# A change to a kernel

A Trainium2 kernel in raw Bass. Each change is traced through the code before it is run; then its result is given, and at the end why.

## The inputs

From the reference program:

~~~python
kernel_name = 'mk_gnn_resnorm_d1_gnn_r8_3a8f78'
_drawn_inputs = setup_inputs
def setup_inputs(seed: int=0):
    np.random.seed(seed)
    _w = jnp.asarray
    def _rec_inputs():
        import jax
        import jax.numpy as jnp
        _gk = jax.random.key(seed)
        x = -8.776e-05 + 1 * jax.random.normal(jax.random.fold_in(_gk, 1), (6250, 256), jnp.float32)
        _s = jax.random.randint(jax.random.fold_in(_gk, 2), (100000,), 0, 6250, jnp.int32)
        _d = jax.random.randint(jax.random.fold_in(_gk, 3), (100000,), 0, 6250, jnp.int32)
        _loop = jnp.arange(6250, dtype=jnp.int32)
        src = jnp.concatenate([_s, _d, _loop])
        dst = jnp.concatenate([_d, _s, _loop])
        _o = jnp.argsort(dst, stable=True)
        src = src[_o]
        dst = dst[_o]
        edge_type_16 = jax.random.randint(jax.random.fold_in(_gk, 12), (206250,), 0, 16, jnp.int32)
        edge_weight1 = jax.random.uniform(jax.random.fold_in(_gk, 13), (206250, 1), jnp.float32, 0.0, 0.999998)
        return (x, src, dst, edge_type_16, edge_weight1)
    x, src, dst, edge_type_16, edge_weight1 = _rec_inputs()
    def _L0_gnn_setup():
        import jax, jax.numpy as jnp
        import numpy as np
        N_NODES = 2500
        N_EDGES = 40000
        NUM_RELS = 16
        IN_FEAT = 256
        OUT_FEAT = 256
        key = jax.random.key(seed)
        k_h, k_w, k_n, k_s, k_d, k_r = jax.random.split(key, 6)
        h = jax.random.normal(k_h, (N_NODES, IN_FEAT), dtype=jnp.float32)
        weight = jax.random.normal(k_w, (NUM_RELS, IN_FEAT, OUT_FEAT), dtype=jnp.float32)
        norm = jax.random.uniform(k_n, (N_EDGES, 1), dtype=jnp.float32)
        src = jax.random.randint(k_s, (N_EDGES,), 0, N_NODES, dtype=jnp.int32)
        dst = jax.random.randint(k_d, (N_EDGES,), 0, N_NODES, dtype=jnp.int32)
        rel_type = jax.random.randint(k_r, (N_EDGES,), 0, NUM_RELS, dtype=jnp.int32)
        return {'h': h, 'weight': weight, 'norm': norm, 'src': src, 'dst': dst, 'rel_type': rel_type}
    _L0_gnn_all = _L0_gnn_setup()
    _L0_gnn_in = {k: v for k, v in _L0_gnn_all.items() if k in ('weight',)}
    del _L0_gnn_all
    return {'x': x, 'src': src, 'dst': dst, 'edge_type_16': edge_type_16, 'edge_weight1': edge_weight1, 'L0_gnn_weight': _L0_gnn_in['weight']}
def setup_inputs(seed=0):
    import zlib
    import numpy as np
    out = dict(_drawn_inputs(seed))
    spreads = {}
    factors = {}
    for name, (base, spread) in spreads.items():
        noise = np.random.default_rng([zlib.crc32(name.encode()), seed]).standard_normal(out[name].shape)
        drawn = base * np.exp(spread * noise) if base else spread * noise
        out[name] = jnp.asarray(drawn.astype(out[name].dtype))
    for name, factor in factors.items():
        out[name] = (out[name] * factor).astype(out[name].dtype)
    return out
~~~

## The kernel

This version passes the check below. Parts that the changes do not touch are left out, as marked.

~~~python
from collections import namedtuple
from contextlib import ExitStack
from itertools import count
from math import ceil, sqrt
import concourse.bass as bass
from concourse import mybir
ALU = mybir.AluOpType
ACT = mybir.ActivationFunctionType
AX_X = mybir.AxisListType.X
F32 = mybir.dt.float32
F32R = mybir.dt.float32r
I32 = mybir.dt.int32
P = 128
EPS = 1e-5
SB = 128
UNIT = 1
SPREAD = 3.9
def windows(nodes, edges):
    degree = edges / nodes
    sigma = sqrt(degree)
    tiles = ceil((degree * SB + SPREAD * sigma * sqrt(SB)) / P)
    spans = []
    for b in range(0, SB, UNIT):
        first = degree * b - SPREAD * sigma * sqrt(b)
        last = degree * (b + UNIT) + SPREAD * sigma * sqrt(b + UNIT)
        spans.append((max(0, int(first // P)), min(tiles - 1, int(last // P))))
    found = []
# ... lines 28 to 31 left out
def part_windows(degree, nodes, tiles):
    sigma = sqrt(degree)
    found = []
    for j in range(tiles):
        hit = [b for b in range(nodes)
               if max(0, degree * b - SPREAD * sigma * sqrt(b)) // P <= j
               <= min(tiles - 1, (degree * (b + 1) + SPREAD * sigma * sqrt(b + 1) + P - 1) // P)]
        if hit:
            found.append((hit[0], hit[-1] + 1))
    return found
Step = namedtuple("Step", "row column first end parts")
def build(nc, x, src, dst, rel, norm, weight, out):
    N, F = x.shape
    E = src.shape[0]
    R = weight.shape[0]
    KH = F // P
    NB = ceil(N / SB)
    LAST = N - (NB - 1) * SB
    WIN = windows(N, E)
    CT = len(WIN)
    CE = CT * P
    GN = 512 // R
    GROUPS = SB // GN
    OPEN = 2
    RING = 11
    PARTS = ceil(N / GN)
    PT = 10
    BT = GROUPS * PT
    PART_EDGES = PT * P
    SHARED = 6
    DEGREE = E / N
    WMAX = max(end - first for first, end in WIN) * R
    FIRST_ENDS = (4, 9, 13, 17, 22, 26, 30, 34)
    SROW = 330
    SROWS = E // SROW
    SP = 125
    SC = SROWS // SP
    PACK = 125
    BOUNDS = PARTS - GROUPS
    HALF = BOUNDS // 2
    FIRST_AT, TOTAL_AT = 16, 212
    PAD_DST = 1 << 19
    assert FIRST_ENDS[-1] == CT - 1 <= BT - 1 and GROUPS % OPEN == 0 and PARTS == GROUPS * NB
    assert SROWS * SROW == E and SP * SC == SROWS and 2 * HALF == BOUNDS <= 192 and E % PACK == 0
    plan = [[Step(t, t, first, end, [(g, max(first, g * GN), min(end, (g + 1) * GN)) for g in range(GROUPS)
                                     if first < (g + 1) * GN and end > g * GN])
             for t, (first, end) in enumerate(WIN)]]
    for b in range(1, NB):
        steps = []
        for s in range(GROUPS):
            part, base = GROUPS * b + s, GN * s
            if part > GROUPS:
                steps.append(Step(PT * s, BT + s, base - SHARED, base, [(part - 1, base - SHARED, base)]))
            for j, (first, end) in enumerate(part_windows(DEGREE, min(GN, N - GN * part), PT)):
                steps.append(Step(PT * s + j, PT * s + j, base + first, base + end,
                                  [(part, base + first, base + end)]))
        plan.append(steps)
    LAST_TILES = len([1 for step in plan[NB - 1] if step.row >= BT - PT and step.column < BT])
    length = [len(steps) for steps in plan] + [BT, BT]
    start_of = [sum(length[:b]) for b in range(NB + 3)]
    flat = [(b, step) for b in range(NB) for step in plan[b]]
    opens, closes, row_done = {}, {}, {}
    for n, (b, step) in enumerate(flat):
        row_done[b, step.row] = n
        for part, _, _ in step.parts:
            opens.setdefault(part, n)
            closes[part] = n
    ends = [n for n, (b, step) in enumerate(flat)
            if (step.row in FIRST_ENDS if b == 0 else step.column >= BT or step.row % PT == 4) or n == len(flat) - 1]
    ends_before = [sum(1 for end in ends if end < n) for n in range(len(flat))]
    EVAC_LAG = 4
    HELPED = [b for b in range(4, NB - 1) if b % 3 == 1]
    HELPED_ROW = BT - PT + 6
    AT_ONCE = 8
    FETCH = (8, 40, 16, 40, 24)
    SLOTS = 3
    CONVERT, TURN, COPY, KEYS = range(4)
    FIRST_PREPARE = (14, 15, 16, 17)
    SECOND_PREPARE = (1, 2, 4, 6)
    PREPARE = (18, 21, 26, 31)
    AHEAD = 2
    SEEK_ROW, SEEK_GATHER, SEEK_EDGE, SEEK_TURN, SEEK_TABLE, SEEK_COUNTS, SEEK_COPY = 2, 8, 10, 9, 11, 12, 13
    WEIGHTS_AT = {12 + n * 23 // R: n for n in range(R)}
    WEIGHTS_BEFORE = 2
    SURE = 8
    CONFIRM = 3
    PRODUCT_FROM = 6
    NORM_AT = 10
    ENDED_AT, TOTAL_STEP, FLAG_AT = 12, 14, 18
    def products_at(b, t):
        if b == NB - 1:
            return 2 if PRODUCT_FROM <= t < PRODUCT_FROM + KH * R // 2 else 0
        def upto(t):
            return 0 if t < PRODUCT_FROM else ceil(KH * R * (t - PRODUCT_FROM + 1) / (length[b] - PRODUCT_FROM))
        return upto(t) - upto(t - 1)
    DIRECT = 4
    ET = 125
    NT = E // ET
    NR = 125
    NN = N // NR
    assert NT * ET == E and NN * NR == N and KH * P == F and ET <= P
    acc = nc.dram_tensor("acc", [N, F], F32, kind="Internal").ap()
    packed = nc.dram_tensor("packed", [4, E + PART_EDGES], I32, kind="Internal").ap()
    norm_i = norm.rearrange("e a -> (e a)").bitcast(I32)
    with ExitStack() as ctx:
        def sb(name, shape, dt=F32):
            return ctx.enter_context(nc.sbuf_tensor(name, shape, dt))
        fast = ExitStack()
        def sbf(name, shape, dt=F32):
            return fast.enter_context(nc.sbuf_tensor(name, shape, dt))
        def sem(name):
            return ctx.enter_context(nc.semaphore(name))
# ... lines 144 to 148 left out
        bound_col = sb("bound_col", [P, 2])
        sample_i = sb("sample_i", [P, SC], I32)
        sample = sb("sample", [P, SC])
        below = sb("below", [P, SC, BOUNDS])
        hit_row = sb("hit_row", [P, 2])
        hit_row_i = sb("hit_row_i", [P, 2], I32)
        hit_cnt = sb("hit_cnt", [P, 2])
        first_edge = sb("first_edge", [P, 2])
        first_i = sb("first_i", [1, BOUNDS], I32)
        tiles_row = sb("tiles_row", [1, BOUNDS])
        tiles_i = sb("tiles_i", [1, BOUNDS], I32)
        tiles_of = sb("tiles_of", [P, BOUNDS])
        ones_row = sb("ones_row", [1, P])
        pad_i = sb("pad_i", [64, 2, PART_EDGES // 64], I32)
        raw = sb("raw", [BT, 4, P], I32)
        raw_f = sb("raw_f", [BT, 3, P])
        meta = sb("meta", [P, SLOTS, 4, BT])
        idx = sb("idx", [P, SLOTS, BT], I32)
# ... lines 167 to 170 left out
        key_hit = sb("key_hit", [P, BT + GROUPS])
        tile_no = sb("tile_no", [P, PT])
        hits = sb("hits", [P, 1])
        total = sb("total", [P, 1])
        first_base = sb("first_base", [P, CT])
        first_width = sb("first_width", [P, CT])
        win_base = sb("win_base", [P, BT + GROUPS])
        win_width = sb("win_width", [P, BT + GROUPS])
        block_base = sb("block_base", [P, NB + 1])
        col_iota = sb("col_iota", [P, WMAX])
        rows = sb("rows", [P, BT, F])
        spread = sb("spread", [P, RING, WMAX])
        xr = sb("xr", [P, F])
        direct_idx = sb("direct_idx", [P, DIRECT], I32)
        z_rows = sb("z_rows", [P, 3, F])
        z, z_own, z_out = (z_rows[:, n, :] for n in range(3))
# ... lines 187 to 190 left out
        flag_f = sb("flag_f", [1, 1])
        flag_i = sb("flag_i", [1, 1], I32)
        w_raw = sb("w_raw", [P, 2, KH, F])
        w_parts = sbf("w_parts", [P, R, KH, 2, F], F32R)
# ... lines 195 to 197 left out
        w_sb = sb("w_sb", [P, R, KH, F])
        g_src = sb("g_src", [P, 1], I32)
        g_dst = sb("g_dst", [P, 1], I32)
        g_rel = sb("g_rel", [P, 1], I32)
        g_norm = sb("g_norm", [P, 1])
        g_dstf = sb("g_dstf", [P, 1])
# ... lines 204 to 211 left out
        g_eq = sb("g_eq", [P, P])
        g_dup = sb("g_dup", [P, P])
        g_ndup = sb("g_ndup", [P, 1])
        g_to = sb("g_to", [P, 1])
        g_toi = sb("g_toi", [P, 1], I32)
        n_stat = sb("n_stat", [P, 6])
        n_mv = sb("n_mv", [P, 2])
        n_std = sb("n_std", [P, 1])
        n_rstd = sb("n_rstd", [P, 1])
        n_out = sb("n_out", [P, F])
        ps_a = ctx.enter_context(nc.psum_tensor("ps_a", [P, OPEN, KH, GN * R], F32))
        ps_m = ctx.enter_context(nc.psum_tensor("ps_m", [P, 512], F32))
        ps_i = ctx.enter_context(nc.psum_tensor("ps_i", [P, 512], F32))
        ps_z = ctx.enter_context(nc.psum_tensor("ps_z", [P, 2, 512], F32))
        spare = rows[:, CT:BT, :].rearrange("p t f -> p (t f)")
        hit_dst = spare[:, 0:2 * SROW].bitcast(I32).rearrange("p (q e) -> p q e", q=2)
        bound_row, first_tile, first_near = (spare[:, n:n + BOUNDS]
                                             for n in range(2 * SROW, 2 * SROW + 3 * BOUNDS, BOUNDS))
        near_rows = below[:, 0:2, :].rearrange("p c b -> p (c b)")[:, 0:F]
        near_src = below[0:1, 2, 0:P].bitcast(I32)
        hit_cmp = z_rows.rearrange("p n f -> p (n f)")[:, 0:2 * SROW].rearrange("p (q e) -> p q e", q=2)
        ps_f = ps_m[:, 256:512]
        iota = ps_i[:, 0:WMAX]
        ps_t = ps_m[:, 0:KH * P].rearrange("p (k e) -> p k e", k=KH)
        ps_d = ps_z[:, 1, 0:P]
        ps_r = ps_a[:, :, 0, :]
        ps_s = ps_z[:, 0, 0:F]
        general_weights_in = sem("general_weights_in")
        constants_made = sem("constants_made")
        acc_filled = sem("acc_filled")
        general_started = sem("general_started")
        tile_edges_in = sem("tile_edges_in")
        src_rows_in = sem("src_rows_in")
        dst_rows_in = sem("dst_rows_in")
        messages_turned = sem("messages_turned")
        messages_copied = sem("messages_copied")
        relation_multiplied = sem("relation_multiplied")
        relation_added = sem("relation_added")
# ... lines 250 to 280 left out
        spreads_made = sem("spreads_made")
        tiles_summed = sem("tiles_summed")
        a_upper_made = sem("a_upper_made")
        products_made = sem("products_made")
# ... lines 285 to 290 left out
        rows_out = sem("rows_out")
        seek_steps = sem("seek_steps")
        flag_steps = sem("flag_steps")
        blocks_counted = sem("blocks_counted")
        count_ended = sem("count_ended")
        rstd_made = sem("rstd_made")
        key_steps = sem("key_steps")
        window_bases_made = sem("window_bases_made")
        window_widths_made = sem("window_widths_made")
        columns_made = sem("columns_made")
        optional_rows_in = sem("optional_rows_in")
        w_upper_made = sem("w_upper_made")
        w_lower_made = sem("w_lower_made")
        a_lower_made = sem("a_lower_made")
        rows_in = [sem(f"rows_in{n}") for n in range(GROUPS * SURE // 2)]
        late_in = [sem(f"late_in{s}") for s in range(GROUPS)]
        near_src_in = sem("near_src_in")
        near_rows_in = [sem(f"near_rows_in{n}") for n in range(2)]
        weights_in = [sem(f"weights_in{n}") for n in range(2)]
        block = ctx.enter_context(nc.Block())
        G = slice(0, ET)
        def wait(eng, s, b, per, more):
            if b * per + more > 0:
                eng.wait_ge(s, b * per + more)
        def blocks(eng, one):
            for k in range(NB + 2):
                one(k, k < NB, 1 <= k <= NB, 2 <= k)
        def signals(n):
            return ends_before[n] + 1 if n >= 0 else 0
        def prepared(b, t, step):
            if b == 0:
                return [1] if t == FIRST_PREPARE[step] else []
            found = [2] if b == 1 and t == SECOND_PREPARE[step] else []
            if t == PREPARE[step] and 3 <= b + AHEAD < NB:
                found.append(b + AHEAD)
            return found
        evacuated_at = {}
        for part, n in closes.items():
            evacuated_at.setdefault(n, []).append(part)
        def columns(b):
            return CT if b == 0 else BT
        def own_tiles(b):
            return [step.row for step in plan[b] if step.column < BT and not helped(b, step.row)]
        def helped(b, row):
            return b in HELPED and row == HELPED_ROW
        def pair(row):
            return row // PT * (SURE // 2) + row % PT // 2
        def is_late(b, row):
            return row % PT >= SURE or (b == 0 and row == CT - 1)
        upto, so_far = {}, {}
        for b in range(NB):
            for row in own_tiles(b):
                if not is_late(b, row):
                    so_far[pair(row)] = so_far.get(pair(row), 0) + 16
            for row in own_tiles(b):
                upto[b, row] = so_far.get(pair(row), 0)
        def arrives(b, row):
            return late_in[row // PT] if is_late(b, row) else rows_in[pair(row)]
        def arrival(b, row):
            if is_late(b, row):
                return late_in[row // PT], 16 if row == CT - 1 else 32
            return rows_in[pair(row)], upto[b, row]
        def fast_sync(sp):
            def load_edges(b):
                for s in range(GROUPS):
                    n = GROUPS * (b - 1) + s
                    first = sp.value_load(first_i[0:1, n:n + 1], min_val=0, max_val=E)
                    sp.dma_start(raw[PT * s:PT * s + PT, :, :],
                                 packed[:, bass.ds(first, PART_EDGES)].rearrange("a (j p) -> j a p", p=P)).then_inc(
                                     edges_in, 16)
            def open_tile(b):
                if b > HELPED[0]:
                    sp.wait_ge(tiles_summed, signals(row_done[b - 3, HELPED_ROW]))
                n = GROUPS * b - 1
                first = sp.value_load(first_i[0:1, n:n + 1], min_val=0, max_val=E)
                sp.dma_start(near_src[:, :], packed[0:1, bass.ds(first + HELPED_ROW % PT * P, P)]).then_inc(
                    near_src_in, 16)
                sp.wait_ge(near_src_in, 16 * (HELPED.index(b) + 1))
            def fetch_rows(b, chunk):
                tile = next((h for h in HELPED if h - 3 <= b < h), None)
                stage = {(-3, 1): 0, (-2, 0): 1, (-2, 1): 2, (-1, 0): 3, (-1, 1): 4}.get((b - tile, chunk)) if tile else None
                if stage is None:
                    return
                if stage == 0:
                    open_tile(tile)
                for p in range(sum(FETCH[:stage]), sum(FETCH[:stage + 1]), AT_ONCE):
                    _, found = nc.values_load_multi_w_load_instructions(
                        near_src[0:1, p:p + AT_ONCE], engines=[mybir.EngineType.SP], min_val=0, max_val=N - 1)
                    for q, row in enumerate(found):
                        sp.dma_start(near_rows[p + q:p + q + 1, :], x[bass.ds(row, 1), :]).then_inc(
                            near_rows_in[HELPED.index(tile) % 2], 16)
            def raw_left(b):
                sp.wait_ge(edges_converted, b)
                sp.wait_ge(edges_turned, b)
            def load_weights(n):
                if n >= 2:
                    sp.wait_ge(w_lower_made, n - 1)
                sp.dma_start(w_raw[:, n % 2, :, :], weight[n, :, :].rearrange("(k p) n -> p k n", p=P)).then_inc(
                    weights_in[n % 2], 16)
            sp.dma_start(direct_idx[:, :], src[0:DIRECT * P].rearrange("(j p) -> p j", p=P),
                         allow_slow_non_contiguous=True).then_inc(direct_idx_in, 16)
            for a, v in enumerate((src, dst, rel, norm_i)):
                sp.dma_start(raw[0:CT, a, :], v[0:CE].rearrange("(j p) -> j p", p=P)).then_inc(edges_in, 16)
            sp.dma_start(sample_i[0:SP, :], dst.rearrange("(p c e) -> p c e", c=SC, e=SROW)[:, :, 0],
                         allow_slow_non_contiguous=True).then_inc(samples_in, 16)
            sp.dma_start(xr[:, :], x[0:SB, :]).then_inc(own_rows_in, 16)
# ... lines 397 to 407 left out
            load_edges(3)
            for b in range(1, NB):
                if b + 3 < NB:
                    raw_left(b + 3)
                    load_edges(b + 3)
                fetch_rows(b, 0)
                sp.wait_ge(rows_normalised, b)
                rows_of = min(SB, N - b * SB)
                sp.dma_start(out[(b - 1) * SB:b * SB, :], z_out[:, :]).then_inc(rows_out, 16)
                sp.dma_start(xr[0:rows_of, :], x[b * SB:b * SB + rows_of, :]).then_inc(own_rows_in, 16)
                fetch_rows(b, 1)
            sp.wait_ge(rows_normalised, NB)
            EVEN = LAST // 16 * 16
            sp.dma_start(out[(NB - 1) * SB:N - LAST + EVEN, :], z_out[0:EVEN, :]).then_inc(rows_out, 16)
            sp.dma_start(out[N - LAST + EVEN:N, :], z_out[EVEN:LAST, :]).then_inc(rows_out, 16)
            flag = uncounted(sp)
            sp.wait_ge(rows_out, (NB + 1) * 16)
            return flag
        def fast_pool(pool):
            pool.memset(ident[:, :], 0.0).then_inc(constants_made, 1)
# ... lines 428 to 432 left out
            pool.affine_select(out=ident[:, :], in_=ident[:, :], compare_op=ALU.not_equal, fill=1.0,
                               base=0, pattern=[[-1, P]], channel_multiplier=1).then_inc(constants_made, 1)
            pool.iota(tile_no[:, :], [[1, PT]], base=0, channel_multiplier=0,
                      allow_small_or_imprecise_dtypes=True).then_inc(constants_made, 1)
            pool.memset(pad_i[:, 0, :], 0).then_inc(padding_made, 1)
# ... lines 438 to 445 left out
            def gather(b, row, arrived):
                index = direct_idx[:, row:row + 1] if b == 0 and row < DIRECT else idx[:, b % SLOTS, row:row + 1]
                pool.indirect_dma_start(rows[:, row, :], None, x,
                                        bass.IndirectOffsetOnAxis(ap=index, axis=0)).then_inc(arrived, 16)
            def confirm(s):
                pool.wait_ge(late_in[s], gathered[s])
                pool.sem_inc(optional_rows_in, 1)
            def buffers_left(b, row):
                used = [row_done[b - 1, r] for r in range(row, row + 5) if (b - 1, r) in row_done]
                if used:
                    pool.wait_ge(tiles_summed, signals(max(used)))
            def gather_first():
                pool.wait_ge(direct_idx_in, 16)
# ... lines 459 to 493 left out
        def fast_vector(dve):
            seek_step = count(1)
            key_step = count(1)
            def done(ins):
                ins.then_inc(seek_steps, 1)
                dve.wait_ge(seek_steps, next(seek_step))
            def seek_samples():
                dve.wait_ge(samples_in, 16)
                done(dve.tensor_copy(sample[0:SP, :], sample_i[0:SP, :]))
                for c in range(SC):
                    dve.tensor_scalar(below[0:SP, c, :], bound_row[0:SP, :], sample[0:SP, c:c + 1], None,
                                      ALU.is_gt).then_inc(samples_compared, 1)
            B = slice(0, HALF)
            def seek_row():
                dve.wait_ge(samples_counted, 1)
                done(dve.tensor_scalar(hit_row[B, :], ps_f[B, 0:2], -1.0, 0.0, ALU.add, ALU.max))
                dve.tensor_copy(hit_row_i[B, :], hit_row[B, :]).then_inc(hit_row_made, 1)
            def seek_edge():
                dve.wait_ge(hit_row_in, 32)
                for q in range(2):
                    done(dve.tensor_scalar(hit_cmp[B, q, :], hit_dst[B, q, :], bound_col[B, q:q + 1], None, ALU.is_lt))
                    done(dve.reduce_sum(hit_cnt[B, q:q + 1], hit_cmp[B, q, :], axis=AX_X))
                dve.scalar_tensor_tensor(out=first_edge[B, :], in0=hit_row[B, :], scalar=float(SROW),
                                         in1=hit_cnt[B, :], op0=ALU.mult, op1=ALU.add).then_inc(first_edge_made, 1)
            def seek_table():
# ... lines 519 to 522 left out
                done(dve.tensor_scalar(first_near[0:1, :], first_tile[0:1, :], float(-(1 << 23)), None, ALU.add))
                dve.tensor_scalar(first_i[0:1, :], first_near[0:1, :], float(P), None, ALU.mult).then_inc(
                    first_edges_ready, 1)
                done(dve.tensor_tensor(tiles_row[0:1, 0:BOUNDS - 1], first_near[0:1, 1:BOUNDS],
# ... lines 527 to 530 left out
            def seek_copy():
                later = sorted({step.column: step for step in plan[2]}.items())
                for column, step in later:
                    dve.memset(win_base[:, column:column + 1], float(step.first * R - 1)).then_inc(window_bases_made, 1)
                    dve.memset(win_width[:, column:column + 1], float((step.end - step.first) * R)).then_inc(
                        window_bases_made, 1)
                dve.wait_ge(window_bases_made, len(first_runs) + 3 + 2 * len(later))
                dve.wait_ge(tile_counts_spread, 1)
                dve.tensor_copy(tiles_of[:, :], ps_f[:, FIRST_AT:FIRST_AT + BOUNDS]).then_inc(tile_counts_copied, 1)
            def key_done(ins):
                ins.then_inc(key_steps, 1)
                dve.wait_ge(key_steps, next(key_step))
            def count_keys(upto, width, k):
                key_done(dve.tensor_tensor(key_in[:, 0:upto], key[:, k, 0:upto], width[:, :], ALU.is_le))
                key_done(dve.scalar_tensor_tensor(out=key_hit[:, 0:upto], in0=key[:, k, 0:upto], scalar=1.0,
                                                  in1=key_in[:, 0:upto], op0=ALU.is_ge, op1=ALU.mult))
                key_done(dve.reduce_sum(hits[:, :], key_hit[:, 0:upto], axis=AX_X))
                dve.tensor_tensor(total[:, :], total[:, :], hits[:, :], ALU.add).then_inc(blocks_counted, 1)
            def first_keys():
                dve.wait_ge(edges_copied, 1)
                m = meta[:, 0, :, 0:CT]
                dve.tensor_copy(idx[:, 0, 0:CT], m[:, 0, :]).then_inc(keys_made, 1)
                key_done(dve.scalar_tensor_tensor(out=key_a[:, 0:CT], in0=m[:, 1, :], scalar=float(R), in1=m[:, 2, :],
                                                  op0=ALU.mult, op1=ALU.add))
                key_done(dve.scalar_tensor_tensor(out=key[:, 0, 0:CT], in0=key_a[:, 0:CT], scalar=block_base[:, 0:1],
                                                  in1=first_base[:, :], op0=ALU.subtract, op1=ALU.subtract))
                count_keys(CT, first_width, 0)
# ... lines 558 to 580 left out
            def normalise(b):
# ... lines 582 to 594 left out
                dve.tensor_scalar(z_out[:, :], z[:, :], z_mv[:, 0:1], z_rstd[:, :],
                                  ALU.subtract, ALU.mult).then_inc(rows_normalised, 1)
            def lower_part(part):
                b, g = part // GROUPS, part % GROUPS
                for h in range(KH):
                    dve.wait_ge(a_upper_made, KH * part + h + 1)
                    nodes = min(GN, N - GN * part)
                    at_g = slice(g * GN, g * GN + nodes)
                    dve.tensor_tensor(a_lo[:, b % 2, h, :, at_g],
                                      ps_a[:, g % OPEN, h, 0:nodes * R].rearrange("p (n r) -> p r n", r=R),
                                      a_hi[:, b % 2, h, :, at_g].bitcast(F32), ALU.subtract).then_inc(
                                          a_lower_made, 1)
            def tile_block(b, sums, products, rows_):
                for t in range(length[b]):
                    n = start_of[b] + t
                    if b == NB - 2 and t == ENDED_AT:
                        dve.wait_ge(blocks_counted, NB)
                        dve.sem_inc(count_ended, 1)
                    if b == NB - 2 and t == FLAG_AT:
                        dve.wait_ge(flag_steps, 1)
                        dve.tensor_scalar(flag_f[:, :], ps_f[0:1, TOTAL_AT:TOTAL_AT + 1], float(E), None,
                                          ALU.not_equal).then_inc(flag_steps, 1)
                        dve.wait_ge(flag_steps, 2)
                        dve.tensor_copy(flag_i[:, :], flag_f[:, :]).then_inc(flag_steps, 1)
                    if sums:
                        if b == 0 and t in WEIGHTS_AT:
                            w = WEIGHTS_AT[t]
                            dve.wait_ge(w_upper_made, w + 1)
                            dve.tensor_tensor(w_parts[:, w, :, 1, :], w_raw[:, w % 2, :, :],
                                              w_parts[:, w, :, 0, :].bitcast(F32), ALU.subtract).then_inc(w_lower_made, 1)
                        for ahead in prepared(b, t, KEYS):
                            keys(ahead)
                        if b == 0 and t in seek:
                            seek[t]()
                        step = plan[b][t]
                        width = (step.end - step.first) * R
                        if n >= RING:
                            dve.wait_ge(tiles_summed, signals(n - RING))
                        dve.tensor_scalar(spread[:, n % RING, 0:width], iota[:, 0:width],
                                          key[:, b % SLOTS, step.column:step.column + 1],
                                          meta[:, b % SLOTS, 3, step.row:step.row + 1],
                                          ALU.is_equal, ALU.mult).then_inc(spreads_made, 1)
                    for part in evacuated_at.get(n - EVAC_LAG - 1, ()):
                        lower_part(part)
                    if rows_ and t == NORM_AT:
                        normalise(b)
            first_runs = runs([step.first * R for step in plan[0]])
            for base, t0, t1 in first_runs:
                dve.memset(first_base[:, t0:t1], float(base - 1)).then_inc(window_bases_made, 1)
            dve.memset(spare[:, 2 * SROW + BOUNDS:], 0.0).then_inc(window_bases_made, 1)
            dve.memset(total[:, :], 0.0).then_inc(window_bases_made, 1)
            dve.memset(ones_row[:, :], 1.0).then_inc(window_bases_made, 1)
            dve.memset(ones[:, :], 1.0).then_inc(columns_made, 1)
            dve.memset(eps_col[:, :], EPS).then_inc(columns_made, 1)
            dve.wait_ge(window_bases_made, len(first_runs) + 3)
            dve.wait_ge(window_widths_made, len(runs([step.end - step.first for step in plan[0]])))
            dve.wait_ge(constants_made, 6)
            dve.tensor_copy(iota, col_iota[:, :]).then_inc(columns_made, 1)
# ... lines 653 to 657 left out
        def runs(values):
            starts = [n for n, v in enumerate(values) if n == 0 or v != values[n - 1]]
            return [(values[n], n, m) for n, m in zip(starts, starts[1:] + [len(values)])]
        def fast_scalar(act):
            def convert_edges(b):
                wait(act, edges_in, b, 64, 64)
                wait(act, edges_turned, b, 1, 0)
                C = columns(b)
                act.activation(raw_f[0:C, :, :], raw[0:C, 0:3, :], ACT.Copy).then_inc(edges_converted, 1)
            def copy_edges(b):
                k, C = b % SLOTS, columns(b)
                wait(act, edges_turned, b, 1, 1)
                if b >= SLOTS:
                    act.wait_ge(spreads_made, start_of[b - SLOTS + 1])
                act.activation(meta[:, k, :, 0:C], ps_m[:, 0:4 * C].rearrange("p (a t) -> p a t", a=4),
                               ACT.Copy).then_inc(edges_copied, 1)
            def pack_edges():
                for a, v in enumerate((src, dst, rel, norm_i)):
                    act.dma_start(packed[a, 0:E].rearrange("(p e) -> p e", p=PACK),
                                  v.rearrange("(p e) -> p e", p=PACK)).then_inc(edges_packed, 16)
                act.wait_ge(padding_made, 2)
                for a in range(4):
                    act.dma_start(packed[a, E:E + PART_EDGES].rearrange("(p e) -> p e", p=64),
                                  pad_i[:, int(a == 1), :]).then_inc(edges_packed, 16)
            def evacuate(part):
                b, g = part // GROUPS, part % GROUPS
                act.wait_ge(tiles_summed, signals(closes[part]))
                if g == 0:
                    wait(act, products_made, b, 1, -1)
                nodes = min(GN, N - GN * part)
                for h in range(KH):
                    act.activation(a_hi[:, b % 2, h, :, g * GN:g * GN + nodes],
                                   ps_a[:, g % OPEN, h, 0:nodes * R].rearrange("p (n r) -> p r n", r=R),
                                   ACT.Copy).then_inc(a_upper_made, 1)
            def tile_block(b, sums, products, rows_):
                for t in range(length[b]):
                    if sums:
                        if b == 0 and t in WEIGHTS_AT:
                            n = WEIGHTS_AT[t]
                            act.wait_ge(weights_in[n % 2], 16 * (n // 2 + 1))
                            act.activation(w_parts[:, n, :, 0, :], w_raw[:, n % 2, :, :], ACT.Copy).then_inc(
                                w_upper_made, 1)
                        for ahead in prepared(b, t, CONVERT):
                            convert_edges(ahead)
                        for ahead in prepared(b, t, COPY):
                            copy_edges(ahead)
                    for part in evacuated_at.get(start_of[b] + t - EVAC_LAG, ()):
                        evacuate(part)
                    if rows_ and t == NORM_AT:
                        if b == 2:
                            act.wait_ge(columns_made, 2)
                        wait(act, variance_steps, b, 2, -2)
                        act.activation(z_std[:, :], z_mv[:, 1:2], ACT.Sqrt, bias=eps_col[:, :]).then_inc(
                            deviation_made, 1)
            convert_edges(0)
            copy_edges(0)
            pack_edges()
            blocks(act, tile_block)
        def fast_tensor(pe):
            def seek_count():
                pe.wait_ge(columns_made, 2)
                pe.wait_ge(edges_copied, 1)
                pe.wait_ge(samples_compared, SC)
                for q in range(2):
                    for c in range(SC):
                        ins = pe.matmul(ps_f[0:HALF, q:q + 1], below[0:SP, c, q * HALF:(q + 1) * HALF],
                                        ones[0:SP, :], start=c == 0, stop=c == SC - 1)
                ins.then_inc(samples_counted, 1)
            def seek_turn():
                pe.wait_ge(first_edge_made, 1)
                for q in range(2):
                    at_q = FIRST_AT + q * HALF
                    pe.transpose(ps_f[0:1, at_q:at_q + HALF], first_edge[0:HALF, q:q + 1],
                                 ident[0:HALF, 0:HALF]).then_inc(first_edge_turned, 1)
            def seek_counts():
                pe.wait_ge(tile_counts_made, 1)
                pe.matmul(ps_f[:, FIRST_AT:FIRST_AT + BOUNDS], ones_row[0:1, :], tiles_row[0:1, :],
                          start=True, stop=True).then_inc(tile_counts_spread, 1)
            def turn_edges(b):
                wait(pe, edges_converted, b, 1, 1)
                wait(pe, edges_copied, b, 1, 0)
                if b == 1:
                    pe.wait_ge(tile_counts_copied, 1)
                C = columns(b)
                for a in range(4):
                    v = raw_f[0:C, a, :] if a < 3 else raw[0:C, a, :].bitcast(F32)
                    ins = pe.transpose(ps_m[:, a * C:(a + 1) * C], v, ident[0:C, 0:C])
                ins.then_inc(edges_turned, 1)
# ... lines 746 to 759 left out
            def tile_block(b, sums, products, rows_):
                done, arrived = 0, set()
                for t in range(length[b]):
                    if sums:
                        n, step = start_of[b] + t, plan[b][t]
                        if b == NB - 2 and t == TOTAL_STEP:
                            pe.wait_ge(count_ended, 1)
                            pe.matmul(ps_f[0:1, TOTAL_AT:TOTAL_AT + 1], total[:, :], ones[:, :], start=True,
                                      stop=True).then_inc(flag_steps, 1)
                        for ahead in prepared(b, t, TURN):
                            turn_edges(ahead)
                        if b == 0 and t == SEEK_TURN:
                            seek_turn()
                        if b == 0 and t == SEEK_COUNTS:
                            seek_counts()
                        pe.wait_ge(spreads_made, n + 1)
                        if step.row not in arrived:
                            arrived.add(step.row)
                            if helped(b, step.row):
                                h = HELPED.index(b)
                                pe.wait_ge(near_rows_in[h % 2], 16 * P * (h // 2 + 1))
                            elif b == 0 or step.row % PT < SURE:
                                if arrival(b, step.row) not in arrived:
                                    arrived.add(arrival(b, step.row))
                                    pe.wait_ge(*arrival(b, step.row))
                            elif step.row % PT == SURE:
                                pe.wait_ge(optional_rows_in, GROUPS * (b - 1) + step.row // PT + 1)
                        for h in range(KH):
                            for part, begin, stop in step.parts:
                                if opens[part] == n and part >= OPEN:
                                    pe.wait_ge(a_lower_made, KH * (part - OPEN) + h + 1)
                            for part, begin, stop in step.parts:
                                g, zero = part % GROUPS, (part % GROUPS) * GN
                                if begin < 0:
                                    zero -= SB
                                ins = pe.matmul(
                                    ps_a[:, g % OPEN, h, (begin - zero) * R:(stop - zero) * R],
                                    (near_rows if helped(b, step.row) else rows[:, step.row, :])[:, h * P:(h + 1) * P],
                                    spread[:, n % RING, (begin - step.first) * R:(stop - step.first) * R],
                                    start=opens[part] == n, stop=False, skip_group_check=True)
                        if n in ends:
                            ins.then_inc(tiles_summed, 1)
                    if products:
                        for _ in range(products_at(b, t)):
                            product(b, done)
                            done += 1
            pe.wait_ge(constants_made, 4)
            turn_edges(0)
            seek_count()
            blocks(pe, tile_block)
        def uncounted(eng):
            eng.wait_ge(flag_steps, 3)
            return eng.value_load(flag_i[0:1, 0:1], min_val=0, max_val=1)
        def general_sync(sp):
            sp.dma_start(acc, x).then_inc(acc_filled, 16)
            sp.dma_start(w_sb[:, :, :, :], weight.rearrange("r (k p) n -> p r k n", p=P)).then_inc(
                general_weights_in, 16)
            sp.wait_ge(general_started, 1)
            sp.wait_ge(acc_filled, 16)
            with sp.Fori(0, NT) as i:
                sp.wait_ge(tile_ended, i + 1)
                sp.sem_inc(ticks, 1)
                at = bass.ds(i * ET, ET)
                sp.dma_start(g_src[G, :], src[at].rearrange("(p a) -> p a", a=1)).then_inc(tile_edges_in, 16)
                sp.dma_start(g_dst[G, :], dst[at].rearrange("(p a) -> p a", a=1)).then_inc(tile_edges_in, 16)
                sp.dma_start(g_rel[G, :], rel[at].rearrange("(p a) -> p a", a=1)).then_inc(tile_edges_in, 16)
                sp.dma_start(g_norm[G, :], norm[at, :]).then_inc(tile_edges_in, 16)
            sp.wait_ge(tile_ended, NT + 1)
            with sp.Fori(0, NN) as t:
                sp.dma_start(g_rows[0:NR, :], acc[bass.ds(t * NR, NR), :]).then_inc(norm_rows_in, 16)
                sp.wait_ge(norm_rows_made, t + 1)
                sp.sem_inc(ticks, 1)
                sp.dma_start(out[bass.ds(t * NR, NR), :], n_out[0:NR, :]).then_inc(norm_rows_stored, 16)
                sp.wait_ge(norm_rows_stored, t * 16 + 16)
                sp.sem_inc(ticks, 1)
        def general_pool(pool):
# ... lines 836 to 844 left out
            last_row = pool.to_reg(N - 1)
            with pool.Fori(0, NT) as i:
                pool.wait_ge(tile_edges_in, i * 64 + 64)
                pool.sem_inc(ticks, 1)
                pool.indirect_dma_start(g_rows[G, :], None, x, bass.IndirectOffsetOnAxis(ap=g_src[G, :], axis=0),
                                        bounds_check=last_row, oob_is_err=False).then_inc(src_rows_in, 16)
                pool.indirect_dma_start(g_cur[G, :], None, acc, bass.IndirectOffsetOnAxis(ap=g_dst[G, :], axis=0),
                                        bounds_check=last_row, oob_is_err=False).then_inc(dst_rows_in, 16)
                pool.wait_ge(rows_updated, i + 1)
# ... lines 854 to 858 left out
        def general_vector(dve):
# ... lines 860 to 862 left out
                def done(ins):
                    ins.then_inc(general_steps, 1)
# ... lines 865 to 897 left out
            L = slice(0, NR)
            with dve.Fori(0, NN) as t:
# ... lines 900 to 913 left out
                dve.sem_inc(norm_rows_made, 1)
        def general_scalar(act):
            with act.Fori(0, NT) as i:
                act.wait_ge(messages_turned, i * 3 + 2)
                act.activation(g_msgT[:, :, 0:ET], ps_t[:, :, 0:ET], ACT.Copy).then_inc(messages_copied, 1)
            with act.Fori(0, NN) as t:
                act.wait_ge(norm_variance_made, t + 1)
                act.activation(n_std[0:NR, :], n_mv[0:NR, 1:2], ACT.Sqrt, bias=eps_col[0:NR, :]).then_inc(
                    norm_deviation_made, 1)
        def general_tensor(pe):
# ... lines 924 to 941 left out
        def _(sp):
            flag = fast_sync(sp)
            with sp.If(flag == 1):
                general_sync(sp)
        @block.gpsimd
        def _(pool):
            fast_pool(pool)
            with pool.If(uncounted(pool) == 1):
                general_pool(pool)
        @block.vector
        def _(dve):
            fast_vector(dve)
            with dve.If(uncounted(dve) == 1):
                general_vector(dve)
        @block.scalar
        def _(act):
            fast_scalar(act)
            with act.If(uncounted(act) == 1):
                general_scalar(act)
        @block.tensor
        def _(pe):
            fast_tensor(pe)
            with pe.If(uncounted(pe) == 1):
                general_tensor(pe)
_INS = ["x", "src", "dst", "edge_type_16", "edge_weight1", "L0_gnn_weight"]
def kernel(**inputs):
# ... lines 968 to 972 left out
    for name in _INS:
        a = np.ascontiguousarray(inputs[name])
        arrays[f"in_{name}"] = a
        args.append(nc.dram_tensor(f"in_{name}", a.shape, mybir.dt.from_np(a.dtype), kind="ExternalInput").ap())
    out = nc.dram_tensor("out", inputs["x"].shape, F32, kind="ExternalOutput").ap()
# ... lines 978 to 980 left out
~~~

## The check

Each version is built for the chip and then run in the instruction-level simulator with its race detector on. The run must end, and the outputs must be finite and agree with the reference within bounds. A version can fail by a data race, a semaphore race, a deadlock, NaN or inf, wrong values, a read of memory that it has not written, or a refusal by the build. The simulator fills memory that was never written with NaN and refuses most reads of bytes that still belong to an earlier tile.

## Change 1, to the kernel above

~~~diff
--- before.py
+++ after.py
@@ -103,7 +103,10 @@
     HELPED = [b for b in range(4, NB - 1) if b % 3 == 1]
     HELPED_ROW = BT - PT + 6
     AT_ONCE = 8
-    FETCH = (8, 40, 16, 40, 24)
+    FETCH = (16, 32, 24, 32, 24)
+    EASED = [b for b in range(6, NB - 1) if b % 4 == 2]
+    EASED_ROW = BT - 2 * PT + 6
+    EASE = (12,) * 6 + (8,) * 7
     SLOTS = 3
     CONVERT, TURN, COPY, KEYS = range(4)
     FIRST_PREPARE = (14, 15, 16, 17)
@@ -227,8 +230,10 @@
         hit_dst = spare[:, 0:2 * SROW].bitcast(I32).rearrange("p (q e) -> p q e", q=2)
         bound_row, first_tile, first_near = (spare[:, n:n + BOUNDS]
                                              for n in range(2 * SROW, 2 * SROW + 3 * BOUNDS, BOUNDS))
-        near_rows = below[:, 0:2, :].rearrange("p c b -> p (c b)")[:, 0:F]
-        near_src = below[0:1, 2, 0:P].bitcast(I32)
+        unused = below[:, :, :].rearrange("p c b -> p (c b)")
+        near_rows, near_src = unused[:, 0:F], unused[0:1, 2 * F:2 * F + P].bitcast(I32)
+        NODE = "an edge's source is a node's number, as the row gathers take it too"
+        ease_rows, ease_src = unused[:, F:2 * F], unused[0:1, 2 * F + P:2 * F + 2 * P].bitcast(I32)
         hit_cmp = z_rows.rearrange("p n f -> p (n f)")[:, 0:2 * SROW].rearrange("p (q e) -> p q e", q=2)
         ps_f = ps_m[:, 256:512]
         iota = ps_i[:, 0:WMAX]
@@ -306,6 +311,8 @@
         late_in = [sem(f"late_in{s}") for s in range(GROUPS)]
         near_src_in = sem("near_src_in")
         near_rows_in = [sem(f"near_rows_in{n}") for n in range(2)]
+        ease_src_in = sem("ease_src_in")
+        ease_rows_in = [sem(f"ease_rows_in{n}") for n in range(2)]
         weights_in = [sem(f"weights_in{n}") for n in range(2)]
         block = ctx.enter_context(nc.Block())
         G = slice(0, ET)
@@ -330,9 +337,11 @@
         def columns(b):
             return CT if b == 0 else BT
         def own_tiles(b):
-            return [step.row for step in plan[b] if step.column < BT and not helped(b, step.row)]
+            return [step.row for step in plan[b] if step.column < BT and not helped(b, step.row) and not eased(b, step.row)]
         def helped(b, row):
             return b in HELPED and row == HELPED_ROW
+        def eased(b, row):
+            return b in EASED and row == EASED_ROW
         def pair(row):
             return row // PT * (SURE // 2) + row % PT // 2
         def is_late(b, row):
@@ -375,7 +384,8 @@
                     open_tile(tile)
                 for p in range(sum(FETCH[:stage]), sum(FETCH[:stage + 1]), AT_ONCE):
                     _, found = nc.values_load_multi_w_load_instructions(
-                        near_src[0:1, p:p + AT_ONCE], engines=[mybir.EngineType.SP], min_val=0, max_val=N - 1)
+                        near_src[0:1, p:p + AT_ONCE], engines=[mybir.EngineType.SP], min_val=0, max_val=N - 1,
+                        skip_runtime_bounds_check_because=NODE)
                     for q, row in enumerate(found):
                         sp.dma_start(near_rows[p + q:p + q + 1, :], x[bass.ds(row, 1), :]).then_inc(
                             near_rows_in[HELPED.index(tile) % 2], 16)
@@ -689,6 +699,31 @@
                     act.activation(a_hi[:, b % 2, h, :, g * GN:g * GN + nodes],
                                    ps_a[:, g % OPEN, h, 0:nodes * R].rearrange("p (n r) -> p r n", r=R),
                                    ACT.Copy).then_inc(a_upper_made, 1)
+            def open_tile(b):
+                if b > EASED[0]:
+                    act.wait_ge(tiles_summed, signals(row_done[b - 4, EASED_ROW]))
+                n = GROUPS * b - 2
+                first = act.value_load(first_i[0:1, n:n + 1], min_val=0, max_val=E)
+                act.dma_start(ease_src[:, :], packed[0:1, bass.ds(first + EASED_ROW % PT * P, P)]).then_inc(
+                    ease_src_in, 16)
+            def fetch_rows(part):
+                b = part // GROUPS
+                tile = next((h for h in EASED if h - 4 <= b < h and part >= GROUPS * (h - 4) + 2), None)
+                if tile is None:
+                    return
+                stage = part - GROUPS * (tile - 4) - 2
+                if stage == 0:
+                    open_tile(tile)
+                    return
+                if stage == 1:
+                    act.wait_ge(ease_src_in, 16 * (EASED.index(tile) + 1))
+                for p in range(sum(EASE[:stage - 1]), sum(EASE[:stage]), 4):
+                    _, found = nc.values_load_multi_w_load_instructions(
+                        ease_src[0:1, p:p + 4], engines=[mybir.EngineType.Activation], min_val=0, max_val=N - 1,
+                        skip_runtime_bounds_check_because=NODE)
+                    for q, row in enumerate(found):
+                        act.dma_start(ease_rows[p + q:p + q + 1, :], x[bass.ds(row, 1), :]).then_inc(
+                            ease_rows_in[EASED.index(tile) % 2], 16)
             def tile_block(b, sums, products, rows_):
                 for t in range(length[b]):
                     if sums:
@@ -703,6 +738,7 @@
                             copy_edges(ahead)
                     for part in evacuated_at.get(start_of[b] + t - EVAC_LAG, ()):
                         evacuate(part)
+                        fetch_rows(part)
                     if rows_ and t == NORM_AT:
                         if b == 2:
                             act.wait_ge(columns_made, 2)
@@ -778,12 +814,20 @@
                             if helped(b, step.row):
                                 h = HELPED.index(b)
                                 pe.wait_ge(near_rows_in[h % 2], 16 * P * (h // 2 + 1))
+                            elif eased(b, step.row):
+                                h = EASED.index(b)
+                                pe.wait_ge(ease_rows_in[h % 2], 16 * P * (h // 2 + 1))
                             elif b == 0 or step.row % PT < SURE:
                                 if arrival(b, step.row) not in arrived:
                                     arrived.add(arrival(b, step.row))
                                     pe.wait_ge(*arrival(b, step.row))
                             elif step.row % PT == SURE:
                                 pe.wait_ge(optional_rows_in, GROUPS * (b - 1) + step.row // PT + 1)
+                        gathered = rows[:, step.row, :]
+                        if helped(b, step.row):
+                            gathered = near_rows
+                        elif eased(b, step.row):
+                            gathered = ease_rows
                         for h in range(KH):
                             for part, begin, stop in step.parts:
                                 if opens[part] == n and part >= OPEN:
@@ -794,7 +838,7 @@
                                     zero -= SB
                                 ins = pe.matmul(
                                     ps_a[:, g % OPEN, h, (begin - zero) * R:(stop - zero) * R],
-                                    (near_rows if helped(b, step.row) else rows[:, step.row, :])[:, h * P:(h + 1) * P],
+                                    gathered[:, h * P:(h + 1) * P],
                                     spread[:, n % RING, (begin - step.first) * R:(stop - step.first) * R],
                                     start=opens[part] == n, stop=False, skip_group_check=True)
                         if n in ends:
~~~

### Trace

1. The diff, hunk by hunk.
- Constants: `FETCH` is re-split; `EASED`, `EASED_ROW` and `EASE` are new.
- Views of `below`: `near_src` moves; `ease_rows` and `ease_src` are new; `NODE` is a string.
- Three semaphores: `ease_src_in` and two `ease_rows_in`.
- `own_tiles` drops eased rows; `eased` is new.
- The SP row loads gain a `skip_runtime_bounds_check_because` argument.
- ACT gains `open_tile` and `fetch_rows`, called after each `evacuate`.
- PE waits for eased rows and picks its stationary operand from `gathered`.

2. Numbers. N=6250, E=206250, F=256, R=16, so GN=32, GROUPS=4, NB=49, PARTS=196, BOUNDS=192, SC=5, BT=40. `HELPED` is 4, 7, ..., 46 (15 blocks), row 36. `EASED` is 6, 10, ..., 46 (11 blocks), row 26. The new `FETCH` has running sums 16, 48, 72, 104, 128, all multiples of `AT_ONCE`=8, so every helped row is still loaded exactly once. `EASE` is 6·12 + 7·8 = 128, every part a multiple of 4.

3. Do the views fit and stay disjoint? `unused` has 5·192 = 960 columns. `near_rows` takes 0–255, `ease_rows` 256–511, `near_src` 512–639 on partition 0, `ease_src` 640–767 on partition 0. There is no overlap and 768 < 960. `below` is fp32, so the I32 bitcast matches `packed`. No SBUF is added.

4. Could the earlier life of `below` collide? DVE writes it in `seek_samples`. PE reads it in `seek_count`, which runs before `blocks(pe, tile_block)`. ACT first touches the new views at part 10, after `act.wait_ge(tiles_summed, signals(closes[part]))`, and that count is incremented by later PE matmuls. The Trainium skill's TensorE page states that matmuls start and complete in program order, so the reads are over. DVE's writes precede them through `samples_compared`. For SP's moved `near_src`, the printed chain is `samples_counted`, `hit_row_made`, the edge search and `first_edges_ready`; SP's own wait on that lies in its left-out lines, but SP also waits on `raw_left(4)` before `fetch_rows(1, 1)`. `edges_converted` reaching 4 means ACT has passed PE's work of block 0. This place is closed.

5. The stage schedule, by hand. For tile 6, `part >= 4*2+2` gives part 10 as stage 0; part 11 is stage 1 and loads p=0, 4, 8; stage 6 ends at 72; part 23 is stage 13, loading 120 and 124. Part 23 has b=5 < 6, so it still belongs to tile 6. Parts 24 and 25 have b=6 and tile 10 wants part ≥ 26, so they return `None`. For a middle tile, 26, parts 90 to 103 are used. The last tile, 46, uses 170 to 183. Each tile gets 128 row DMAs, 16 each, which is 2048.

6. Is the right run of edges opened? Row 26 is s=2, j=6. `load_edges(b)` uses `n = GROUPS*(b-1)+s`, which is 4b−2 for s=2, the same as `n = GROUPS * b - 2`. For b=46 that is 182 < 192. The source offset is `first + 6*128`, with 128 elements; at first=E it ends at E+896, inside E+1280. Edge p goes to partition p, as the `(j p)` layout and the PE transpose put `key` and `meta` there. The values are sources, or 0 from the pad, so `x[row]` stays inside N.

7. Has ACT an order after the writes of `first_i` and `packed`? `first_i` is written by DVE in `seek_table`, which runs in block 0, step 11. DVE then increments `spreads_made` on later steps, PE waits on those, and `tiles_summed` brings the order to ACT by part 10. For `packed`, SP's `load_edges` reads it before `edges_in`, and ACT's `convert_edges(1)` waits `edges_in` at 128. SP's wait on `edges_packed` is in the left-out lines, but the passing block-1 loads need it before that DMA. So the order reaches ACT.

8. `ease_src`: the DMA increments `ease_src_in` by 16, and stage 1 waits 16·(index+1) before any register load. One DMA is in flight per tile, so 16 then 32 are unambiguous. The next tile's DMA comes after 13 stages of loads on the same engine, whose results were already consumed by row-DMA addresses, so no read remains open.

9. Could `ease_rows` be overwritten while PE reads it? Tile 10 opens at part 26 and waits `signals(row_done[6, 26])`. The key exists because degree 33 times 32 nodes gives about 1056 edges, past tile 6 of a part. Part 26 closes at the shared step opening s=3 of block 6, later than row 26, so `evacuate(26)` has already waited at least as far. The wait is met at once and orders PE's reads before the first new row.

10. Deadlock? Part 23 closes on block 6's first step, since the shared step with part−1 is there. ACT reaches `evacuate(23)` at step 4 of block 6 and then issues the last 8 rows. PE needs them at row 26, near step 29. ACT's waits there need only PE's step 0 and the first following `ends` entry, at most a few steps on (row 4). PE's waits on `a_lower_made` before row 26 need parts already evacuated in ACT's program order, and `fetch_rows` has no wait that needs a later PE step. No cycle forms.

11. Are the `ease_rows_in` counts met by the right increments? h=0 waits semaphore 0 at 2048, h=1 semaphore 1 at 2048, h=2 semaphore 0 at 4096, h=10 at 12288. Tile 14's rows start only after PE has finished row 26 of block 10, hence after the wait of block 6. No foreign increment can fill a count, and full multiples of 16 are awaited, as the Trainium skill's DMA page asks.

12. Does the row gather agree with `own_tiles`? `upto` now leaves row 26 out in eased blocks, so pair 11 grows by 16 there for row 27, and by 32 elsewhere. Whether the Pool loop issues gathers from `own_tiles` is in the left-out `gather_block` lines; it cannot be settled here. Helped row 36 is dropped through the same function and works in the printed code, which fits a loop over it. `row_done` still has row 26, so `buffers_left` keeps its keys.

13. Operands: `gathered[:, h*P:(h+1)*P]` is an SBUF fp32 [128,128] stationary operand starting at partition 0, the shape used before. `x[bass.ds(row, 1), :]` to `ease_rows[p:p+1, :]` is [1,256] on both sides; ACT issues plain HWDGE DMAs, which the Trainium skill's DMA page allows. The name `gathered` in PE's `tile_block` is local. The new keyword of the load helper is builder behaviour that no printed line contradicts.

14. Weighing. No fault follows from the printed lines. The riskiest new access is ACT's rewriting of `ease_rows`, closed by `act.wait_ge(tiles_summed, signals(row_done[b - 4, EASED_ROW]))`; on the reading side, PE's 2048-multiple wait closes it. What remains open is the left-out gather loop and the builder's keyword. The forecast is that the version should pass.

Verdict before the run: it passes the check (chance of passing: 88 in 100).

### Result

The version passed the check. It also gave the right result on a Trainium2 chip.

## Why change 1 passed

A near version read memory that it had not written, or went out of bounds:

~~~text
RuntimeError: Attempt to read data for sbuf tensor rows (id: 43) accessed memory that's partially uninitialized
~~~

From that version to this one:

~~~diff
--- before.py
+++ after.py
@@ -105,7 +105,7 @@
     AT_ONCE = 8
     FETCH = (16, 32, 24, 32, 24)
-    EASED = [b for b in range(6, NB - 1) if b % 3 == 0]
+    EASED = [b for b in range(6, NB - 1) if b % 4 == 2]
     EASED_ROW = BT - 2 * PT + 6
-    EASE = (12,) * 10 + (8,)
+    EASE = (12,) * 6 + (8,) * 7
     SLOTS = 3
     CONVERT, TURN, COPY, KEYS = range(4)
@@ -231,8 +231,8 @@
         bound_row, first_tile, first_near = (spare[:, n:n + BOUNDS]
                                              for n in range(2 * SROW, 2 * SROW + 3 * BOUNDS, BOUNDS))
-        spare = below[:, :, :].rearrange("p c b -> p (c b)")
-        near_rows, near_src = spare[:, 0:F], spare[0:1, 2 * F:2 * F + P].bitcast(I32)
+        unused = below[:, :, :].rearrange("p c b -> p (c b)")
+        near_rows, near_src = unused[:, 0:F], unused[0:1, 2 * F:2 * F + P].bitcast(I32)
         NODE = "an edge's source is a node's number, as the row gathers take it too"
-        ease_rows, ease_src = spare[:, F:2 * F], spare[0:1, 2 * F + P:2 * F + 2 * P].bitcast(I32)
+        ease_rows, ease_src = unused[:, F:2 * F], unused[0:1, 2 * F + P:2 * F + 2 * P].bitcast(I32)
         hit_cmp = z_rows.rearrange("p n f -> p (n f)")[:, 0:2 * SROW].rearrange("p (q e) -> p q e", q=2)
         ps_f = ps_m[:, 256:512]
@@ -702,5 +702,5 @@
             def open_tile(b):
                 if b > EASED[0]:
-                    act.wait_ge(tiles_summed, signals(row_done[b - 3, EASED_ROW]))
+                    act.wait_ge(tiles_summed, signals(row_done[b - 4, EASED_ROW]))
                 n = GROUPS * b - 2
                 first = act.value_load(first_i[0:1, n:n + 1], min_val=0, max_val=E)
@@ -709,8 +709,8 @@
             def fetch_rows(part):
                 b = part // GROUPS
-                tile = next((h for h in EASED if h - 3 <= b < h), None)
+                tile = next((h for h in EASED if h - 4 <= b < h and part >= GROUPS * (h - 4) + 2), None)
                 if tile is None:
                     return
-                stage = part - GROUPS * (tile - 3)
+                stage = part - GROUPS * (tile - 4) - 2
                 if stage == 0:
                     open_tile(tile)
~~~

The printed change gives the new flat view of `below` a name of its own: `unused = below[:, :, :].rearrange("p c b -> p (c b)")`. That leaves `spare` naming `rows[:, CT:BT, :]`, 1280 columns, when `fast_vector` runs later and looks the name up.

There, `dve.memset(spare[:, 2 * SROW + BOUNDS:], 0.0)` zeroes columns 852 to 1279 of the `rows` tail: from column 84 of row 38 through row 39. The near version bound `spare` to the view of `below`, 960 columns wide. `hit_dst` and `bound_row`, sliced earlier, kept the old storage, but the memset then zeroed columns 852 to 959 of `below` and left columns 852 to 1279 of the `rows` tail without their zeros.

The message names exactly that tensor: `rows` is "partially uninitialized". It does not name the reader. A matmul on row 38 or 39, whose gathers count as late, is likely; the gather lines are left out.

The rule comes from Python's late lookup of a closed-over name in the code, and from the check's refusal of unwritten bytes. The schedule and `EASE` edits also differ between the versions, but none of them takes away the writer of `rows`.

The new views are safe for their own reasons: disjoint columns, and `act.wait_ge(tiles_summed, signals(row_done[b - 4, EASED_ROW]))` before rows are replaced.

The trace in hindsight. The forecast was right. Steps 3, 4, 9 and 11 carried it, on placement, reuse order and counts; they recount correctly. None asked whether the view's new name meets a later use of `spare`, the point the near run turns on.

Step 10 is false in "the first following `ends` entry, at most a few steps on (row 4)": block 6's first step has `step.column >= BT`, so it is itself in `ends`, and its own signal meets the wait. No cycle forms either way.

Step 12 rested on the left-out `gather_block`, step 13 on the builder's keyword, and steps 4 and 7 partly on left-out waits of SP. The pass settles that the build takes the keyword and that the gather counts agree.

To carry over. When a change adds a view under a local name, look for every later use of that name in nested functions: rebinding it redirects an existing initialising write, even though views sliced earlier keep their storage.
